# A change to a kernel

A Trainium2 kernel in raw Bass. Each change is traced through the code before it is run; then its result is given, and at the end why.

## The inputs

From the reference program:

~~~python
kernel_name = 'mk_decoder_postln_d1_seqx_r4_85ff9e'
~~~

The reference program's inputs, by name, type and shape:

~~~text
x: float32 [32, 128, 256]
ctx_1024: float32 [32, 128, 256]
L0_attn_W_in: float32 [1024, 256]
L0_attn_W_conv: float32 [512, 1, 4]
L0_attn_b_conv: float32 [512]
L0_attn_W_x: float32 [32, 512]
L0_attn_W_dt: float32 [512, 512]
L0_attn_b_dt: float32 [512]
L0_attn_W_out: float32 [256, 512]
L0_attn_A_log: float32 [512, 16]
L0_attn_D: float32 [512]
L0_xattn_w_q: float32 [256, 256]
L0_xattn_b_q: float32 [256]
L0_xattn_w_k: float32 [256, 256]
L0_xattn_b_k: float32 [256]
L0_xattn_w_v: float32 [256, 256]
L0_xattn_b_v: float32 [256]
L0_xattn_w_o: float32 [256, 256]
L0_xattn_b_o: float32 [256]
L0_ffn_w1: float32 [1024, 256]
L0_ffn_b1: float32 [1024]
L0_ffn_w2: float32 [256, 1024]
L0_ffn_b2: float32 [256]
~~~

## The kernel

This version passes the check below. Parts that the changes do not touch are left out, as marked.

~~~python
import concourse.bass as bass
from concourse import mybir
from contextlib import ExitStack
def decoder_layer(nc, xT_d, x_d, ctxT_d, w_inT_d, w_conv_d, b_conv_d, w_xT_d, w_dtT_d, b_dt_d, w_outT_d,
                  A_log_d, D_d, wq_d, bq_d, wk_d, bk_d, wv_d, bv_d, wo_d, bo_d, w1_d, b1_d, w2_d, b2_d,
                    out_d, x2_d, b_rows_d, wints_d):
    fp32, bf16 = mybir.dt.float32, mybir.dt.bfloat16
    ALU, ACT, AX = mybir.AluOpType, mybir.ActivationFunctionType, mybir.AxisListType
    SEQS, L, DM = x_d.shape
    P = 128
    KM = DM // P
    DI = w_dtT_d.shape[0]
    C = DI // P
    NS = A_log_d.shape[1]
    TAPS = w_conv_d.shape[1]
    B = 4
    TOK = B * L
    TILES = SEQS // B
    H, DH = 16, DM // 16
    HG = 4
    NG = H // HG
    HP = P // DH
    VW = DH + 1
    CT = 32
    FF = w1_d.shape[0]
    FC = FF // P
    PAD = TAPS - 1
    BG = 4
    N_CONSTS_V = 7
    NP = NS // 2
    LN_EPS = 1e-5
    Q_EPS = 1e-8
    BIG = 2.0 ** 60
    MAGIC = 1.5 * 2.0 ** 23
    MASKED = -4.0e9
    ctx = ExitStack()
    with ctx:
        def sb(name, shape, dt=fp32):
            return ctx.enter_context(nc.sbuf_tensor(name, shape, dt))
        def sem(name):
            return ctx.enter_context(nc.semaphore(name))
# ... lines 42 to 44 left out
        w_out = sb("w_out", [P, C, DM])
# ... lines 46 to 50 left out
        A = sb("A", [P, C, NS])
# ... lines 52 to 66 left out
        xres = sb("xres", [P, B, DM])
# ... lines 68 to 70 left out
        xg = sb("xg", [P, 2, C, 2, TOK])
# ... lines 72 to 82 left out
        r1 = xres
# ... lines 84 to 92 left out
        KB = sb("KB", [P, 2, KM, HP, L])
# ... lines 94 to 96 left out
        PT = sb("PT", [P, 2, HG, L])
# ... lines 98 to 146 left out
        bank = [ctx.enter_context(nc.psum_tensor(f"bank{i}", [P, 512], fp32)) for i in range(8)]
# ... lines 148 to 155 left out
        xres_in = sem("xres_in")
# ... lines 157 to 198 left out
        y_done = sem("y_done")
        wout_full = sem("wout_full")
        r1_done = sem("r1_done")
        ln_stats = [sem("ln1_stats"), sem("ln2_stats")]
        ln_mv = [sem("ln1_mv"), sem("ln2_mv")]
# ... lines 204 to 216 left out
        ot_full = sem("ot_full")
        ot_copied = sem("ot_copied")
        oq_full = sem("oq_full")
        rden_done = sem("rden_done")
# ... lines 221 to 258 left out
        class Tile:
            def __init__(self, r, k):
                self.r, self.k = r, k
                self.t = 2 * r + k
                self.half = r + k // 2
                self.slot = k % 2
            def next(self):
                return Tile(self.r, self.k + 1)
            def prev(self):
                return Tile(self.r, self.k - 1)
        def counted(eng, count):
            eng.reg_add(count, count, 1)
            return eng.snap(count)
        FIRST, LAST = Tile(0, 0), Tile(TILES // 2 - 1, 1)
        def main_loop(eng, step):
            step(FIRST, True, False)
            with eng.Fori(0, (TILES - 2) // 2) as r:
                for k in (1, 2):
                    step(Tile(r, k), True, True)
            step(LAST, False, True)
        def ffn_loop(eng, first_product, second_product):
            def chunks(g):
                for f in range(FC):
                    first_product(g, f)
            def sequences(g):
                for b in range(B):
                    second_product(g, b)
            chunks(FIRST)
            with eng.Fori(0, (TILES - 2) // 2) as r:
                for k in range(2):
                    chunks(Tile(r, k + 1))
                    sequences(Tile(r, k))
            chunks(LAST)
            sequences(LAST.prev())
            sequences(LAST)
        SLOTS = C * NS
        LEAD = 2
        FRONT_AT = (0, 11, 24, 33)
        FRONT_PIECES = 9
        KV_AT = {2: 0, 18: 1, 42: 2, 44: 3}
        DT_AT = (51, 3, 19, 35)
        DT_PIECES = 6
        B_AT = 46
        ATT_AT = (3, 14, 26, 37)
        ATT_PIECES = 27
        def front_pieces(p):
            return [(chunk, p - at) for chunk, at in enumerate(FRONT_AT) if 0 <= p - at < FRONT_PIECES]
        def dt_piece(p):
            for chunk, at in enumerate(DT_AT):
                if 0 <= p - at < DT_PIECES:
                    return chunk, p - at, chunk == 0
            return None
        def att_pieces(p):
            return [(b, p - at) for b, at in enumerate(ATT_AT) if 0 <= p - at < ATT_PIECES]
        def chunk_before(t, c):
            return (t, c - 1) if c else (t.prev(), C - 1)
        def ahead(t, p, has_next):
            c, n = divmod(p + LEAD, NS)
            if c < C:
                return t, c, n
            return (t.next(), 0, n) if has_next else None
        def rows(dram):
            return dram.rearrange("(k p) n -> p k n", p=P)
        WEIGHTS = [(w1raw, rows(w1_d)), (w2raw, rows(w2_d)), (w_in[:, :, :], rows(w_inT_d)),
                   (w_dt[:, :, :], rows(w_dtT_d)), (w_out[:, :, :], rows(w_outT_d)),
                   (w_xb[:, :, :], rows(w_xT_d)[:, :, NS:2 * NS]),
                   (cw[:, :, :], rows(w_conv_d)), (A[:, :, :], rows(A_log_d))]
        WEIGHTS += [(w_att[:, i, :, :], rows(w)) for i, w in enumerate((wq_d, wk_d, wv_d, wo_d))]
        WEIGHTS += [(dst[:, :], src) for dst, src in
                    ((cb, b_conv_d), (bdt, b_dt_d), (Dc, D_d), (bq, bq_d), (bk, bk_d), (b1, b1_d))]
        WEIGHTS += [(dst[:, :], src.partition_broadcast(P)) for dst, src in ((bv, bv_d), (bo, bo_d))]
        ALL_WEIGHTS = 16 * len(WEIGHTS)
        @block.sync
        def _(sp):
            def load_xT(f):
                sp.dma_start(xT[:, f.slot, :, :], rows(xT_d)[:, :, bass.ds(f.t * TOK, TOK)]).then_inc(xT_in[f.slot], 16)
            def load_ctx(f):
                sp.dma_start(ctxT[:, :, :], rows(ctxT_d)[:, :, bass.ds(f.t * TOK, TOK)]).then_inc(ctx_in, 16)
            def load_xres(f):
                sp.dma_start(xres[:, :, :], x_d.rearrange("s l d -> l s d")[:, bass.ds(f.t * B, B), :])\
                    .then_inc(xres_in, 16)
            def store_b(f):
                sp.wait_ge(b_copied, f.t + 1)
                sp.dma_start(b_rows_d[bass.ds(f.t, 1), :, :].rearrange("a n t -> (a n) t"), b_sb[:, :])\
                    .then_inc(b_stored, 16)
                sp.wait_ge(b_stored, 16 * (f.t + 1))
            def spread_b(f, g, first):
                if not first:
                    sp.wait_ge(u_done, NS * (C * f.t - 1) + BG * (g + 1))
                sp.dma_start(Bb[:, BG * g:BG * g + BG, :],
                             b_rows_d[bass.ds(f.t, 1), BG * g:BG * g + BG, :].rearrange("a n t -> (a n) t")
                             .partition_broadcast(P)).then_inc(b_spread[g], 16)
            def key_blocks(a, b, first=False):
                if b == 0:
                    sp.wait_ge(wq_stored, 16)
                    sp.wait_ge(kv_copied, C * a.t + C)
                    if first:
                        sp.wait_ge(blocks_zero, 1)
                if b >= 2 or not first:
                    sp.wait_ge(s_full, NG * (B * a.t + b - 1))
                for m in range(KM):
                    for h in range(HP):
                        sp.dma_start(KB[DH * h:DH * h + DH, b % 2, m, h, :],
                                     kT[DH * h:DH * h + DH, m, b * L:b * L + L]).then_inc(kb_in[b % 2], 16)
            def store_x2(a, b):
                sp.wait_ge(x2_done, B * a.t + b + 1)
                sp.dma_start(x2_d[bass.ds(B * a.t + b, 1), :, :].rearrange("a l d -> (a l) d"), x2[:, b % 2, :])\
                    .then_inc(x2_stored[b % 2], 16)
# ... lines 367 to 423 left out
            for b in range(2, B):
                store_x2(LAST, b)
            sp.wait_ge(s_full, NG * SEQS)
            sp.dma_start(wq_flat, wints_d).then_inc(wq_back, 16)
            for s in range(2):
                sp.wait_ge(x2_stored[s], 16 * SEQS // 2)
            sp.dma_start(x2all[:, SEQS - B:, :], x2_d.rearrange("s l d -> l s d")[:, SEQS - B:, :])\
                .then_inc(x2_back, 16)
            with sp.Fori(0, TILES // 2) as r:
                for k in range(2):
                    g = Tile(r, k)
                    sp.wait_ge(x3_done, B * g.t + B)
                    sp.dma_start(out_d.rearrange("s l d -> l s d")[:, bass.ds(B * g.t, B), :], x3[k])\
                        .then_inc(out_stored[k], 16)
            for s in range(2):
                sp.wait_ge(out_stored[s], 16 * TILES // 2)
        @block.gpsimd
        def _(pool):
            nc.gpsimd.memset(identf[:, :], 0.0).then_inc(consts, 1)
            nc.gpsimd.memset(mask[:, :, :], 0.0).then_inc(consts, 1)
            pool.wait_ge(consts, 2)
            nc.gpsimd.affine_select(out=identf[:, :], in_=identf[:, :], compare_op=ALU.not_equal, fill=1.0,
                                    base=0, pattern=[[-1, P]], channel_multiplier=1).then_inc(consts, 1)
            nc.gpsimd.affine_select(out=mask[:, :, :], in_=mask[:, :, :], compare_op=ALU.is_ge, fill=MASKED,
                                    base=0, pattern=[[0, HG], [-1, L]], channel_multiplier=1).then_inc(consts, 1)
            pool.wait_ge(consts, 4)
            nc.gpsimd.tensor_copy(identb[:, :], identf[:, :]).then_inc(consts, 1)
            def silu(f, chunk, has_prev):
                pool.wait_ge(sg_done, C * f.t + chunk + 1)
                if chunk == 0 and has_prev:
                    pool.wait_ge(wout_full, 2 * (f.t - 1))
                nc.gpsimd.tensor_tensor(xg[:, f.slot, chunk, :, :], zz[:, :, :], sg[:, :, :], ALU.mult)\
                    .then_inc(xg_done, 1)
            def dt_x(t, c):
                pool.wait_ge(dt_done, C * t.t + c + 1)
                nc.gpsimd.tensor_tensor(v[:, c % 2, :], dt[:, c % 2, :], xg[:, t.slot, c, 0, :], ALU.mult)\
                    .then_inc(v_done, 1)
            def drive(t, c, n, first=False):
                s = NS * (C * t.t + c) + n
                if n == 0:
                    pool.wait_ge(v_done, C * t.t + c + 1)
                if c == 0 and n % BG == 0:
                    pool.wait_ge(b_spread[n // BG], 16 * (t.t + 1))
                if not (first and c == 0 and n < 4):
                    pool.wait_ge(scan_done, s - 3)
                nc.gpsimd.tensor_tensor(u[:, n % 4, :], v[:, c % 2, :], Bb[:, n, :], ALU.mult).then_inc(u_done, 1)
            def x1_bias(a, b):
                pool.wait_ge(x1_done, B * a.t + b + 1)
                nc.gpsimd.tensor_tensor(x1b[:, b % 2, :], x1[:, :], bo[:, :], ALU.add).then_inc(x1b_done, 1)
            def step(t, has_next, has_prev):
                for p in range(SLOTS):
                    at = ahead(t, p, has_next)
                    if at:
                        drive(*at, first=not has_prev and at[0] is t)
                    if has_prev:
                        for b, piece in att_pieces(p):
                            if piece == 5:
                                x1_bias(t.prev(), b)
                    if has_next:
                        for chunk, piece in front_pieces(p):
                            if piece == 8:
                                silu(t.next(), chunk, has_prev)
                    at = dt_piece(p)
                    if at and at[1] == 5 and (has_next or not at[2]):
                        dt_x(t.next() if at[2] else t, at[0])
            pool.wait_ge(wq_copied, 8)
            pool.wait_ge(wq_stored, 16)
            nc.gpsimd.memset(KB[:, :, :, :, :], 0.0).then_inc(blocks_zero, 1)
            for c in range(C):
                silu(FIRST, c, False)
            dt_x(FIRST, 0)
            for n in range(LEAD):
                drive(FIRST, 0, n, first=True)
            main_loop(pool, step)
            for b in range(B):
                x1_bias(LAST, b)
            pool.wait_ge(run_max, TILES)
            nc.gpsimd.partition_all_reduce(g1, mxs[:, B:B + 1], P, bass.bass_isa.ReduceOp.max).then_inc(g1_done, 1)
            pool.wait_ge(hmax_done, 1)
            nc.gpsimd.partition_all_reduce(g2, hmax, P, bass.bass_isa.ReduceOp.max).then_inc(g2_done, 1)
            pool.wait_ge(b2q_done, 1)
            pool.wait_ge(x2_back, 16 * TILES)
            with pool.Fori(0, TILES) as g:
                pool.wait_ge(r3_done, B * g)
                nc.gpsimd.tensor_tensor(x2b, x2all[:, bass.ds(B * g, B), :],
                                        b2q.unsqueeze(1).to_broadcast([P, B, DM]), ALU.add).then_inc(x2b_done, 1)
        @block.scalar
        def _(act):
# ... lines 512 to 514 left out
            for i in range(8):
                act.wait_ge(wq_full, i + 1)
                src = bank[4 + i % 4][:, 0:KM * P].bitcast(bf16)
                if i < 4:
                    nc.scalar.copy(w1q[:, :, 2 * i * P:(2 * i + 2) * P], src.rearrange("p (k f) -> p k f", k=KM))\
                        .then_inc(wq_copied, 1)
                else:
                    nc.scalar.copy(w2q[:, 2 * (i - 4):2 * (i - 4) + 2, :], src.rearrange("p (f o) -> p f o", f=2))\
                        .then_inc(wq_copied, 1)
# ... lines 524 to 542 left out
            def b_copy(f):
                act.wait_ge(bp_full, f.t + 1)
                act.wait_ge(b_stored, 16 * f.t)
                nc.scalar.copy(b_sb[:, :], fb[0:NS, :]).then_inc(b_copied, 1)
            def dt_stage(t, c, piece, has_prev):
                j = C * t.t + c
                if piece == 1:
                    act.wait_ge(dtp_full, j + 1)
                    act.wait_ge(dt_done, j)
                    if c or has_prev:
                        act.wait_ge(y_done, j - 1)
                    nc.scalar.activation(e2[:, :], fb[:, :], ACT.Exp, bias=bdt[:, c:c + 1]).then_inc(dt_exp, 1)
                if piece == 3:
                    act.wait_ge(dt_cut, j + 1)
                    nc.scalar.activation(e2[:, :], e2[:, :], ACT.Ln, bias=1.0).then_inc(dt_ln, 1)
            def keys(t, m, has_prev):
                act.wait_ge(kv_full, C * t.t + KM + m + 1)
                if has_prev and m == 0:
                    for s in range(2):
                        act.wait_ge(kb_in[s], 16 * H * (B // 2) * t.t)
                nc.scalar.activation(kT[:, m, :], fb[:, :], ACT.Identity, bias=bk[:, m:m + 1])\
                    .then_inc(kv_copied, 1)
            def decay(t, c, n, first=False):
                s = NS * (C * t.t + c) + n
                if n == 0:
                    act.wait_ge(dt_done, C * t.t + c + 1)
                if not (first and c == 0 and n < 4):
                    act.wait_ge(scan_done, s - 3)
                nc.scalar.activation(dA[:, n % 4, :].rearrange("p (b l) -> p b l", b=B)[:, :, 1:],
                                     dt[:, c % 2, :].rearrange("p (b l) -> p b l", b=B)[:, :, 1:],
                                     ACT.Exp, scale=A[:, c, n:n + 1]).then_inc(dA_done, 1)
            def norm(which, i):
                act.wait_ge(ln_mv[which], i + 1)
                nc.scalar.activation(lv[which][:, :], mv[which][:, 1:2], ACT.Ln, bias=eps[:, :])\
                    .then_inc(ln_lv[which], 1)
                act.wait_ge(ln_lv[which], i + 1)
                nc.scalar.activation(rs[which][:, :], lv[which][:, :], ACT.Exp, scale=-0.5).then_inc(ln_rs[which], 1)
            def exps(i, g):
                act.wait_ge(max_done, NG * i + g + 1)
                for h in range(HG):
                    nc.scalar.activation(Pr[:, g % 2, h, :], sbank[g % 2][:, h * L:h * L + L], ACT.Exp,
                                         bias=nmax[:, g % 2, h:h + 1]).then_inc(exp_done, 1)
            def pt_copy(i, g):
                act.wait_ge(pt_full, NG * i + g + 1)
                nc.scalar.copy(PT[:, g % 2, :, :], pb[:, :].rearrange("p (h l) -> p h l", h=HG)).then_inc(pt_copied, 1)
            def ot_copy(i, g):
                act.wait_ge(ot_full, NG * i + g + 1)
                nc.scalar.copy(OTs[:, g, :], ob[:, 0:L]).then_inc(ot_copied, 1)
            def attention(a, b, n):
                i = B * a.t + b
                if n == 3:
                    norm(0, i)
                if n == 6:
                    act.wait_ge(x1T_full, i + 1)
                    nc.scalar.copy(x1T[:, :, :], pb[:, 0:KM * L].rearrange("p (k l) -> p k l", k=KM))\
                        .then_inc(x1T_copied, 1)
                if n == 8:
                    act.wait_ge(q_full, i + 1)
                    for m in range(KM):
                        nc.scalar.activation(qT[:, m, :], ob[:, m * L:m * L + L], ACT.Identity,
                                             bias=bq[:, m:m + 1], scale=float(DH) ** -0.5).then_inc(q_copied, 1)
                if 15 <= n < 15 + NG:
                    ot_copy(i, n - 15)
                if 13 <= n < 13 + NG:
                    pt_copy(i, n - 13)
                if 11 <= n < 11 + NG:
                    exps(i, n - 11)
                if n == 22:
                    act.wait_ge(ont_full, i + 1)
                    nc.scalar.copy(OnT, ab[:, 0:KM * L].rearrange("p (k l) -> p k l", k=KM))\
                        .then_inc(ont_copied, 1)
                if n == 25:
                    norm(1, i)
# ... lines 616 to 646 left out
            def xq_copy(g):
                act.wait_ge(xqt_full, g + 1)
                nc.scalar.copy(xqT[:, :, g * TOK:g * TOK + TOK],
                               bank[4 + g % 2][:, :].bitcast(bf16).rearrange("p (k t) -> p k t", k=KM))\
                    .then_inc(xqt_copied, 1)
# ... lines 652 to 662 left out
            def relu_h(g, f):
                i = FC * g.t + f
                act.wait_ge(h_full, i + 1)
                if f >= 2 or g is not FIRST:
                    act.wait_ge(hq_done, i - 1)
                nc.scalar.activation(hr[:, f % 2, :], bank[f % 4][:, :], ACT.Relu, bias=b1h[:, f:f + 1],
                                     scale=sc1h[:, f:f + 1]).then_inc(h_relu, 1)
            def norm3(g, b):
                i = B * g.t + b
                act.wait_ge(f_mv, i + 1)
                nc.scalar.activation(lv3[:, b:b + 1], mv3[:, 2 * b + 1:2 * b + 2], ACT.Ln, bias=eps[:, :])\
                    .then_inc(f_lv, 1)
                act.wait_ge(f_lv, i + 1)
                nc.scalar.activation(rs3[:, b:b + 1], lv3[:, b:b + 1], ACT.Exp, scale=-0.5).then_inc(f_rs, 1)
            ffn_loop(act, relu_h, norm3)
        @block.vector
        def _(dve):
# ... lines 680 to 684 left out
            def link(ins):
                links[0] += 1
                ins.then_inc(f_link, 1)
                dve.wait_ge(f_link, links[0])
            steps = [0]
            def wstep(ins):
                steps[0] += 1
                ins.then_inc(wq_step, 1)
                dve.wait_ge(wq_step, steps[0])
# ... lines 694 to 702 left out
            for raw, ints, steps_, recip, n_out, wide in ((w1raw, w1i, sw1, rw1, FC, DM), (w2raw, w2i, sw2, rw2, KM, FF)):
# ... lines 704 to 706 left out
                for o in range(n_out):
                    wstep(nc.vector.tensor_scalar(raw[:, o, :], raw[:, o, :], recip[:, o:o + 1], MAGIC, ALU.mult, ALU.add))
                wstep(nc.vector.tensor_scalar(raw, raw, MAGIC - 128.0, MAGIC + 127.0, ALU.max, ALU.min))
                wstep(nc.vector.tensor_scalar(ints, raw, MAGIC, None, ALU.subtract))
            def front(f, chunk, piece):
                j = C * f.t + chunk
                if 1 <= piece <= TAPS:
                    tap = TAPS - piece
                    if piece == 1:
                        dve.wait_ge(x_copied, j + 1)
                        dve.wait_ge(xg_done, j)
                    else:
                        dve.wait_ge(conv_step, TAPS * j + piece - 1)
                    acc = zz[:, 0, :].rearrange("p (b l) -> p b l", b=B)
                    src = pad[:, :, tap:tap + L]
                    if piece == 1:
                        ins = nc.vector.tensor_scalar(acc, src, cw[:, chunk, tap:tap + 1], cb[:, chunk:chunk + 1],
                                                      ALU.mult, ALU.add)
                    else:
                        ins = nc.vector.scalar_tensor_tensor(acc, src, cw[:, chunk, tap:tap + 1], acc,
                                                             ALU.mult, ALU.add)
                    ins.then_inc(conv_step, 1)
                if piece == 6:
                    dve.wait_ge(sg_exp, j + 1)
                    nc.vector.tensor_scalar(sg[:, :, :], sg[:, :, :], BIG, 0.0, ALU.min, ALU.max).then_inc(sg_cut, 1)
            def dt_stage(t, c, piece, has_prev):
                j = C * t.t + c
                if piece == 2:
                    dve.wait_ge(dt_exp, j + 1)
                    nc.vector.tensor_scalar(e2[:, :], e2[:, :], BIG, 0.0, ALU.min, ALU.max).then_inc(dt_cut, 1)
                if piece == 4:
                    dve.wait_ge(dt_ln, j + 1)
                    if has_prev or c >= 2:
                        dve.wait_ge(dA_done, NS * (j - 1))
                        dve.wait_ge(v_done, j - 1)
                    nc.vector.scalar_tensor_tensor(dt[:, c % 2, :], fb[:, :], bdt[:, c:c + 1], e2[:, :],
                                                   ALU.add, ALU.max).then_inc(dt_done, 1)
            def values(t, pair, has_prev):
                dve.wait_ge(kv_full, C * t.t + pair + 1)
                for i in range(2):
                    ins = nc.vector.tensor_tensor(Va[:, t.slot, 2 * pair + i, :, 0:DH],
                                                  fb[:, i * DM:i * DM + DM].rearrange("p (h d) -> p h d", h=H),
                                                  bv[:, :].rearrange("p (h d) -> p h d", h=H), ALU.add)
                ins.then_inc(kv_copied, 1)
            def scan(t, c, n, has_prev):
                s = NS * (C * t.t + c) + n
                if n % 2 and (has_prev or c or n > 1):
                    dve.wait_ge(pair_done, NP * (C * t.t + c) + n // 2)
                dve.wait_ge(dA_done, s + 1)
                dve.wait_ge(u_done, s + 1)
                dst = hodd[:, :] if n % 2 else he[:, n // 2 % 2, :]
                nc.vector.tensor_tensor_scan(dst, dA[:, n % 4, :], u[:, n % 4, :], 0.0, ALU.mult, ALU.add)\
                    .then_inc(scan_done, 1)
            def add_pair(t, c, k, has_prev):
                q = NP * (C * t.t + c) + k
                dve.wait_ge(scan_done, 2 * q + 2)
                if has_prev or c or k >= 4:
                    dve.wait_ge(sum_done, q - 3)
                nc.vector.tensor_tensor(hs[:, k % 4, :], hodd[:, :], he[:, k % 2, :], ALU.add).then_inc(pair_done, 1)
            def gate(t, c):
                j = C * t.t + c
                dve.wait_ge(sum_done, NP * j + NP)
                nc.vector.scalar_tensor_tensor(y1[:, :], xg[:, t.slot, c, 0, :], Dc[:, c:c + 1], ysum[:, :],
                                               ALU.mult, ALU.add).then_inc(y1_done, 1)
                dve.wait_ge(y1_done, j + 1)
                nc.vector.tensor_tensor(xg[:, t.slot, c, 1, :], y1[:, :], xg[:, t.slot, c, 1, :], ALU.mult)\
                    .then_inc(y_done, 1)
            def residual1(a, pair):
                dve.wait_ge(wout_full, 2 * a.t + pair + 1)
                if pair == 0:
                    dve.wait_ge(xres_in, 16 * (a.t + 1))
                nc.vector.tensor_tensor(r1[:, 2 * pair:2 * pair + 2, :],
                                        bank[pair][:, :].rearrange("p (s d) -> p s d", s=2),
                                        xres[:, 2 * pair:2 * pair + 2, :], ALU.add).then_inc(r1_done, 1)
            def norm(which, row):
                nc.vector.bn_stats(st[which][:, :], row).then_inc(ln_stats[which], 1)
                value = counted(dve, norms[which])
                dve.wait_ge(consts_v, N_CONSTS_V)
                dve.wait_ge(ln_stats[which], value)
                nc.vector.bn_aggr(mv[which][:, :], st[which][:, :]).then_inc(ln_mv[which], 1)
            def normed(which, i, dst, row, done):
                dve.wait_ge(ln_rs[which], i + 1)
                nc.vector.tensor_scalar(dst, row, mv[which][:, 0:1], rs[which][:, :], ALU.subtract, ALU.mult)\
                    .then_inc(done, 1)
            def attention(a, b, n):
                i = B * a.t + b
                if n in (1, 2) and b == 0:
                    residual1(a, n - 1)
                if n == 2:
                    if b == 0:
                        dve.wait_ge(r1_done, 2 * a.t + 2)
                    norm(0, r1[:, b, :])
                if n == 4:
                    if b:
                        dve.wait_ge(x1b_done, i)
                    normed(0, i, x1[:, :], r1[:, b, :], x1_done)
                if 10 <= n < 10 + NG:
                    g = n - 10
                    dve.wait_ge(s_full, NG * i + g + 1)
                    nc.vector.tensor_reduce(nmax[:, g % 2, :], sbank[g % 2][:, :].rearrange("p (h l) -> p h l", h=HG),
                                            AX.X, ALU.max, negate=True).then_inc(max_done, 1)
                if n == 20:
                    dve.wait_ge(oq_full, i + 1)
                    heads = ab[:, :].rearrange("p (h w) -> p h w", h=H)
                    nc.vector.reciprocal(rden[:, :].unsqueeze(2), heads[:, :, DH:DH + 1]).then_inc(rden_done, 1)
                    dve.wait_ge(rden_done, i + 1)
                    nc.vector.tensor_tensor(On.rearrange("p (h d) -> p h d", h=H), heads[:, :, 0:DH],
                                            rden[:, :].unsqueeze(2).to_broadcast([P, H, DH]), ALU.mult)\
                        .then_inc(on_done, 1)
                if n == 24:
                    dve.wait_ge(wo_full, i + 1)
                    dve.wait_ge(x1b_done, i + 1)
                    nc.vector.tensor_tensor(r2[:, b % 2, :], ab[:, 0:DM], x1b[:, b % 2, :], ALU.add).then_inc(r2_done, 1)
                    dve.wait_ge(r2_done, i + 1)
                    norm(1, r2[:, b % 2, :])
                if n == 26:
                    if b >= 2:
                        dve.wait_ge(x2_stored[b % 2], 16 * (2 * a.t + b // 2))
                    else:
                        dve.wait_ge(x2_stored[b % 2], 16 * (2 * a.t))
                    normed(1, i, x2[:, b % 2, :], r2[:, b % 2, :], x2_done)
                    dve.wait_ge(x2_done, i + 1)
                    nc.vector.tensor_reduce(mxs[:, b:b + 1], x2[:, b % 2, :], AX.X, ALU.max).then_inc(mx_done, 1)
                    if b == B - 1:
                        dve.wait_ge(mx_done, i + 1)
                        nc.vector.tensor_reduce(mxs[:, B:B + 1], mxs[:, :], AX.X, ALU.max).then_inc(run_max, 1)
            def step(t, has_next, has_prev):
                for p in range(SLOTS):
                    c, n = divmod(p, NS)
                    scan(t, c, n, has_prev)
                    if n % 2 == 0 and n:
                        add_pair(t, c, n // 2 - 1, has_prev)
                    if n == 0 and (c or has_prev):
                        add_pair(*chunk_before(t, c), NP - 1, True)
                    if n == 2 and (c or has_prev):
                        gate(*chunk_before(t, c))
                    if has_prev:
                        for b, piece in att_pieces(p):
                            attention(t.prev(), b, piece)
                    if p in KV_AT and KV_AT[p] < 2:
                        values(t, KV_AT[p], has_prev)
                    if has_next:
                        for chunk, piece in front_pieces(p):
                            front(t.next(), chunk, piece)
                    at = dt_piece(p)
                    if at and (has_next or not at[2]):
                        dt_stage(t.next() if at[2] else t, *at[:2], has_prev or at[2])
            for c in range(C):
                for piece in (1, 2, 3, 4, 6):
# ... lines 856 to 869 left out
            link(nc.vector.tensor_tensor(t8, b1[:, :], r8, ALU.mult))
            link(nc.vector.tensor_scalar(t8, t8, MAGIC, MAGIC, ALU.add, ALU.subtract))
            link(nc.vector.tensor_tensor(b1q, t8, sc1, ALU.mult))
            nc.vector.memset(onesf, 1.0).then_inc(sw2d_done, 1)
# ... lines 874 to 876 left out
            for g in range(TILES):
                dve.wait_ge(xr_relu, g + 1)
                nc.vector.tensor_scalar(xr, xr, 255.0, MAGIC, ALU.min, ALU.add).then_inc(xr_rnd, 1)
                if g:
                    dve.wait_ge(xqt_full, g)
                dve.wait_ge(xr_rnd, g + 1)
                nc.vector.tensor_scalar(xq, xr, MAGIC, None, ALU.subtract).then_inc(xq_done, 1)
            with dve.Fori(0, TILES) as g:
                for f in range(FC):
                    dve.wait_ge(hm_full, FC * g + f + 1)
                    nc.vector.tensor_reduce(hm[:, f, bass.ds(g, 1)], bank[f % 4][:, :], AX.X, ALU.max)\
                        .then_inc(hm_done, 1)
            dve.wait_ge(hm_done, FC * TILES)
            link(nc.vector.tensor_reduce(hx, hm, AX.X, ALU.max))
            link(nc.vector.tensor_tensor(hx, hx, sc1, ALU.mult))
            link(nc.vector.tensor_tensor(hx, hx, b1q, ALU.add))
            link(nc.vector.tensor_reduce(hmax, hx, AX.X, ALU.max))
            nc.vector.tensor_scalar(hmax, hmax, 0.0, None, ALU.max).then_inc(hmax_done, 1)
# ... lines 895 to 900 left out
            dve.wait_ge(sw2_full, 1)
            link(nc.vector.tensor_scalar(sc2, bank[5][:, 0:DM], s2, None, ALU.mult))
            link(nc.vector.reciprocal(r256, sc2))
            link(nc.vector.tensor_tensor(t256, b2, r256, ALU.mult))
            link(nc.vector.tensor_scalar(t256, t256, MAGIC, MAGIC, ALU.add, ALU.subtract))
            nc.vector.tensor_tensor(b2q, t256, sc2, ALU.mult).then_inc(b2q_done, 1)
            def round_h(g, f):
                i = FC * g.t + f
                if f == 0 and g is not FIRST:
                    dve.wait_ge(o_full, B * (g.t - 1))
                dve.wait_ge(h_relu, i + 1)
                nc.vector.tensor_scalar(hr[:, f % 2, :], hr[:, f % 2, :], 255.0, MAGIC, ALU.min, ALU.add)\
                    .then_inc(h_rnd, 1)
                dve.wait_ge(h_rnd, i + 1)
                nc.vector.tensor_scalar(hq[:, g.slot, f, :], hr[:, f % 2, :], MAGIC, None, ALU.subtract)\
                    .then_inc(hq_done, 1)
            def output(g, b):
# ... lines 918 to 921 left out
                dve.wait_ge(o_full, i + 1)
                nc.vector.tensor_tensor(r3[:, b, :], bank[6 + b % 2][:, 0:DM], sc2, ALU.mult).then_inc(o_scaled, 1)
                dve.wait_ge(o_scaled, i + 1)
                nc.vector.tensor_tensor(r3[:, b, :], r3[:, b, :], x2b[:, b, :], ALU.add).then_inc(r3_done, 1)
                dve.wait_ge(r3_done, i + 1)
                nc.vector.bn_stats(st3[:, 6 * b:6 * b + 6], r3[:, b, :]).then_inc(f_stats, 1)
# ... lines 928 to 931 left out
            def rows_out(g, b):
                i = B * g.t + b
                dve.wait_ge(f_rs, i + 1)
                nc.vector.tensor_scalar(x3[g.slot][:, b, :], r3[:, b, :], mv3[:, 2 * b:2 * b + 1], rs3[:, b:b + 1],
                                        ALU.subtract, ALU.mult).then_inc(x3_done, 1)
            def output_step(g, b):
                output(g, b)
                if b:
                    rows_out(g, b - 1)
                if b == B - 1:
                    rows_out(g, b)
                    dve.wait_ge(out_stored[1 - g.slot], 16 * (g.prev().half + 1))
            ffn_loop(dve, round_h, output_step)
        @block.tensor
        def _(pe):
            mm = nc.tensor.matmul
            pe.wait_ge(consts, 5)
            pe.wait_ge(consts_v, N_CONSTS_V)
            pe.wait_ge(weights, ALL_WEIGHTS)
            pe.wait_ge(wq_step, 2 * 5 + FC + KM)
            for i in range(8):
                if i >= 4:
                    pe.wait_ge(wq_copied, i - 3)
                dst = bank[4 + i % 4][:, 0:KM * P].bitcast(bf16)
                for k in range(KM):
                    for f in range(2):
                        if i < 4:
                            ins = nc.tensor.transpose(dst[:, (2 * k + f) * P:(2 * k + f + 1) * P],
                                                      w1i[:, 2 * i + f, k * P:k * P + P], identb[:, :])
                        else:
                            c = 2 * (i - 4) + f
                            ins = nc.tensor.transpose(dst[:, (2 * f + k) * P:(2 * f + k + 1) * P],
# ... lines 964 to 966 left out
            def x_half(f, chunk):
                if chunk == 0:
                    pe.wait_ge(xT_in[f.slot], 16 * (f.half + 1))
                for k in range(KM):
                    ins = mm(fb[:, :], w_in[:, k, chunk * P:chunk * P + P], xT[:, f.slot, k, :],
                             start=k == 0, stop=k == KM - 1)
                ins.then_inc(xp_full, 1)
            def res_half(f, chunk):
                pe.wait_ge(x_copied, C * f.t + chunk + 1)
                for k in range(KM):
                    ins = mm(fb[:, :], w_in[:, k, DI + chunk * P:DI + chunk * P + P], xT[:, f.slot, k, :],
                             start=k == 0, stop=k == KM - 1)
                ins.then_inc(rp_full, 1)
            def keys_values(t, i):
                if i == 0:
                    pe.wait_ge(ctx_in, 16 * (t.t + 1))
                if i < 2:
                    for s in range(2):
                        b = 2 * i + s
                        for k in range(KM):
                            ins = mm(fb[:, s * DM:s * DM + DM], ctxT[:, k, b * L:b * L + L], w_att[:, 2, k, :],
                                     start=k == 0, stop=k == KM - 1)
                else:
                    m = i - 2
                    for k in range(KM):
                        ins = mm(fb[:, :], w_att[:, 1, k, m * P:m * P + P], ctxT[:, k, :],
                                 start=k == 0, stop=k == KM - 1)
                ins.then_inc(kv_full, 1)
            def b_proj(f):
                pe.wait_ge(xg_done, C * f.t + C)
                for k in range(C):
                    ins = mm(fb[0:NS, :], w_xb[:, k, :], xg[:, f.slot, k, 0, :], start=k == 0, stop=k == C - 1)
                ins.then_inc(bp_full, 1)
            def dt_proj(t, c):
                for k in range(C):
                    ins = mm(fb[:, :], w_dt[:, k, c * P:c * P + P], xg[:, t.slot, k, 0, :],
                             start=k == 0, stop=k == C - 1)
                ins.then_inc(dtp_full, 1)
            def add_states(t, c, k, has_prev):
                q = NP * (C * t.t + c) + k
                pe.wait_ge(pair_done, q + 1)
                if k == 0 and (has_prev or c):
                    pe.wait_ge(y1_done, C * t.t + c)
                mm(ysum[:, :], identf[:, :], hs[:, k % 4, :], start=k == 0, stop=k == NP - 1).then_inc(sum_done, 1)
            def out_proj(a, pair):
                if pair == 0:
                    pe.wait_ge(y_done, C * a.t + C)
                    pe.wait_ge(pt_copied, NG * B * a.t)
                else:
                    pe.wait_ge(ot_copied, NG * B * a.t)
                for s in range(2):
                    b = 2 * pair + s
                    for k in range(C):
                        ins = mm(bank[pair][:, s * DM:s * DM + DM], xg[:, a.slot, k, 1, b * L:b * L + L],
                                 w_out[:, k, :], start=k == 0, stop=k == C - 1)
                ins.then_inc(wout_full, 1)
            def scores(b, i, half_i, g):
                if g == 0:
                    pe.wait_ge(q_copied, KM * i + KM)
                    pe.wait_ge(kb_in[b % 2], 16 * H * half_i)
                if g >= 2:
                    pe.wait_ge(exp_done, HG * (NG * i + g - 1))
                m, half = g // 2, g % 2
                mm(sbank[g % 2][:, :], qT[:, m, :], KB[:, b % 2, m, HG * half:HG * half + HG, :], start=True, stop=False)
                mm(sbank[g % 2][:, :], identb[:, :], mask[:, :, :], start=False, stop=True).then_inc(s_full, 1)
            def transpose_exps(i, g):
                pe.wait_ge(exp_done, HG * (NG * i + g + 1))
                if g:
                    pe.wait_ge(pt_copied, NG * i + g)
                for h in range(HG):
                    ins = nc.tensor.transpose(pb[:, h * L:h * L + L], Pr[:, g % 2, h, :], identf[:, :])
                ins.then_inc(pt_full, 1)
            def weigh_values(a, b, i, g):
                pe.wait_ge(pt_copied, NG * i + g + 1)
                if g:
                    pe.wait_ge(ot_copied, NG * i + g)
                for h in range(HG):
                    ins = mm(ob[CT * h:CT * h + VW, 0:L], Va[:, a.slot, b, HG * g + h, :], PT[:, g % 2, h, :],
                             start=True, stop=True)
                ins.then_inc(ot_full, 1)
            def attention(a, b, n):
                i = B * a.t + b
                if n == 0 and b == 0:
                    for pair in range(2):
                        out_proj(a, pair)
                if n == 5:
                    pe.wait_ge(x1_done, i + 1)
                    if b == 0:
                        pe.wait_ge(r1_done, 2 * a.t + 2)
                    else:
                        pe.wait_ge(pt_copied, NG * i)
                    for k in range(KM):
                        ins = nc.tensor.transpose(pb[:, k * L:k * L + L], x1[:, k * P:k * P + P], identf[:, :])
                    ins.then_inc(x1T_full, 1)
                if n == 7:
                    pe.wait_ge(x1T_copied, i + 1)
                    if b:
                        pe.wait_ge(ot_copied, NG * i)
                    for m in range(KM):
                        for k in range(KM):
                            ins = mm(ob[:, m * L:m * L + L], w_att[:, 0, k, m * P:m * P + P], x1T[:, k, :],
                                     start=k == 0, stop=k == KM - 1)
                    ins.then_inc(q_full, 1)
                if 14 <= n < 14 + NG:
                    weigh_values(a, b, i, n - 14)
                if 12 <= n < 12 + NG:
                    transpose_exps(i, n - 12)
                if 9 <= n < 9 + NG:
                    scores(b, i, 2 * a.t + b // 2 + 1, n - 9)
                if n == 19:
                    pe.wait_ge(ot_copied, NG * i + NG)
                    pe.wait_ge(r2_done, i)
                    for g in range(NG):
                        ins = nc.tensor.transpose(ab[:, g * L:g * L + L], OTs[:, g, :], identf[:, :])
                    ins.then_inc(oq_full, 1)
                if n == 21:
                    pe.wait_ge(on_done, i + 1)
                    for k in range(KM):
                        ins = nc.tensor.transpose(ab[:, k * L:k * L + L], On[:, k * P:k * P + P], identf[:, :])
                    ins.then_inc(ont_full, 1)
                if n == 23:
                    pe.wait_ge(ont_copied, i + 1)
                    for k in range(KM):
                        ins = mm(ab[:, 0:DM], OnT[:, k, :], w_att[:, 3, k, :], start=k == 0, stop=k == KM - 1)
                    ins.then_inc(wo_full, 1)
            def front_bank_free(t, p, has_next):
                used = []
                if has_next:
                    used += [(at + k, ("x", "res")[k], chunk) for chunk, at in enumerate(FRONT_AT) for k in range(2)]
                    used += [(B_AT, "B", 0), (DT_AT[0], "dt", 0)]
                used += [(at, "kv", i) for at, i in KV_AT.items()]
                used += [(DT_AT[c], "dt", c) for c in range(1, C)]
                before = sorted(x for x in used if x[0] < p)
                if not before:
# ... lines 1101 to 1103 left out
                if kind == "x":
                    pe.wait_ge(x_copied, C * t.next().t + i + 1)
                elif kind == "res":
                    pe.wait_ge(res_copied, C * t.next().t + i + 1)
                elif kind == "kv":
                    pe.wait_ge(kv_copied, C * t.t + i + 1)
                elif kind == "B":
                    pe.wait_ge(b_copied, t.t + 2)
                else:
                    pe.wait_ge(dt_done, C * t.t + i + 1)
            def step(t, has_next, has_prev):
                for p in range(SLOTS):
                    c, n = divmod(p, NS)
                    if n % 2 and n > 1:
                        add_states(t, c, n // 2 - 1, has_prev)
                    if n == 1 and (c or has_prev):
                        add_states(*chunk_before(t, c), NP - 1, True)
                    if has_prev:
                        for b, piece in att_pieces(p):
                            attention(t.prev(), b, piece)
                    if has_next:
                        for chunk, piece in front_pieces(p):
# ... lines 1126 to 1128 left out
                            if piece == 1:
                                res_half(t.next(), chunk)
                    if p in KV_AT:
                        front_bank_free(t, p, has_next)
                        keys_values(t, KV_AT[p])
                    if p == B_AT and has_next:
                        front_bank_free(t, p, has_next)
                        b_proj(t.next())
                    at = dt_piece(p)
                    if at and at[1] == 0 and (has_next or not at[2]):
                        front_bank_free(t, p, has_next)
                        dt_proj(t.next() if at[2] else t, at[0])
            for c in range(C):
                if c:
# ... lines 1143 to 1155 left out
            for g in range(TILES):
                pe.wait_ge(xq_done, g + 1)
                if g >= 2:
                    pe.wait_ge(xqt_copied, g - 1)
                dst = bank[4 + g % 2][:, :].bitcast(bf16).rearrange("p (k t) -> p k t", k=KM)
                for b in range(B):
                    for k in range(KM):
# ... lines 1163 to 1165 left out
            pe.wait_ge(xqt_copied, TILES)
            mm(bank[5][:, 0:DM], onesf, sw2d, start=True, stop=True).then_inc(sw2_full, 1)
            def products(dst, g, f, full):
                for k in range(KM):
                    ins = mm(dst[:, :], w1q[:, k, f * P:f * P + P], xqT[:, k, bass.ds(g * TOK, TOK)],
                             start=k == 0, stop=k == KM - 1)
                ins.then_inc(full, 1)
            def tile_max(g, first):
                for f in range(FC):
                    if not (first and f < 4):
                        pe.wait_ge(hm_done, FC * g + f - 3)
                    products(bank[f % 4], g, f, hm_full)
# ... lines 1178 to 1182 left out
            def first_products(g, f):
                if f >= 4 or g is not FIRST:
                    pe.wait_ge(h_relu, FC * g.t + f - 3)
                products(bank[f % 4], g.t, f, h_full)
            def second_products(g, b):
                if b == 0:
                    pe.wait_ge(hq_done, FC * g.t + FC)
                if b >= 2:
                    pe.wait_ge(o_scaled, B * g.t + b - 1)
                else:
                    pe.wait_ge(o_scaled, B * g.t)
                for f in range(FC):
                    ins = mm(bank[6 + b % 2][:, 0:DM], hq[:, g.slot, f, b * L:b * L + L], w2q[:, f, :],
                             start=f == 0, stop=f == FC - 1)
                ins.then_inc(o_full, 1)
            ffn_loop(pe, first_products, second_products)
def kernel(x, ctx_1024, L0_attn_W_in, L0_attn_W_conv, L0_attn_b_conv, L0_attn_W_x, L0_attn_W_dt, L0_attn_b_dt,
# ... lines 1200 to 1206 left out
    S, L, D = x.shape
    def cols(a):
        return np.asarray(a).reshape(-1, 128).T
# ... lines 1210 to 1220 left out
    for name, a in by_name.items():
        a = np.ascontiguousarray(a)
        arrays["in_" + name] = a
        args.append(nc.dram_tensor("in_" + name, a.shape, _mybir.dt.from_np(a.dtype), kind="ExternalInput").ap())
    f32 = _mybir.dt.float32
    args.append(nc.dram_tensor("out", (S, L, D), f32, kind="ExternalOutput").ap())
    args.append(nc.dram_tensor("x2_rows", (S, L, D), f32, kind="Internal").ap())
    args.append(nc.dram_tensor("b_rows", (S // 4, 16, 4 * L), f32, kind="Internal").ap())
    args.append(nc.dram_tensor("wq_int", (128, 4096), _mybir.dt.bfloat16, kind="Internal").ap())
# ... lines 1230 to 1233 left out
~~~

## The check

Each version is built for the chip and then run in the instruction-level simulator with its race detector on. The run must end, and the outputs must be finite and agree with the reference within bounds. A version can fail by a data race, a semaphore race, a deadlock, NaN or inf, wrong values, a read of memory that it has not written, or a refusal by the build. The simulator fills memory that was never written with NaN and refuses most reads of bytes that still belong to an earlier tile.

## Change 1, to the kernel above

~~~diff
--- before.py
+++ after.py
@@ -293,12 +293,12 @@
             sequences(LAST)
         SLOTS = C * NS
         LEAD = 2
-        FRONT_AT = (0, 11, 24, 33)
+        FRONT_AT = (0, 12, 24, 32)
         FRONT_PIECES = 9
-        KV_AT = {2: 0, 18: 1, 42: 2, 44: 3}
-        DT_AT = (51, 3, 19, 35)
+        KV_AT = {2: 0, 18: 1, 44: 2, 46: 3}
+        DT_AT = (51, 7, 19, 34)
         DT_PIECES = 6
-        B_AT = 46
+        B_AT = 42
         ATT_AT = (3, 14, 26, 37)
         ATT_PIECES = 27
         def front_pieces(p):
@@ -451,7 +451,7 @@
             def silu(f, chunk, has_prev):
                 pool.wait_ge(sg_done, C * f.t + chunk + 1)
                 if chunk == 0 and has_prev:
-                    pool.wait_ge(wout_full, 2 * (f.t - 1))
+                    pool.wait_ge(wout_full, B * (f.t - 1))
                 nc.gpsimd.tensor_tensor(xg[:, f.slot, chunk, :, :], zz[:, :, :], sg[:, :, :], ALU.mult)\
                     .then_inc(xg_done, 1)
             def dt_x(t, c):
@@ -771,13 +771,12 @@
                 dve.wait_ge(y1_done, j + 1)
                 nc.vector.tensor_tensor(xg[:, t.slot, c, 1, :], y1[:, :], xg[:, t.slot, c, 1, :], ALU.mult)\
                     .then_inc(y_done, 1)
-            def residual1(a, pair):
-                dve.wait_ge(wout_full, 2 * a.t + pair + 1)
-                if pair == 0:
+            def residual1(a, b):
+                dve.wait_ge(wout_full, B * a.t + b + 1)
+                if b == 0:
                     dve.wait_ge(xres_in, 16 * (a.t + 1))
-                nc.vector.tensor_tensor(r1[:, 2 * pair:2 * pair + 2, :],
-                                        bank[pair][:, :].rearrange("p (s d) -> p s d", s=2),
-                                        xres[:, 2 * pair:2 * pair + 2, :], ALU.add).then_inc(r1_done, 1)
+                nc.vector.tensor_tensor(r1[:, b, :], bank[b % 2][:, 0:DM], xres[:, b, :],
+                                        ALU.add).then_inc(r1_done, 1)
             def norm(which, row):
                 nc.vector.bn_stats(st[which][:, :], row).then_inc(ln_stats[which], 1)
                 value = counted(dve, norms[which])
@@ -790,11 +789,11 @@
                     .then_inc(done, 1)
             def attention(a, b, n):
                 i = B * a.t + b
-                if n in (1, 2) and b == 0:
+                if 1 <= n <= B and b == 0:
                     residual1(a, n - 1)
                 if n == 2:
                     if b == 0:
-                        dve.wait_ge(r1_done, 2 * a.t + 2)
+                        dve.wait_ge(r1_done, B * a.t + 2)
                     norm(0, r1[:, b, :])
                 if n == 4:
                     if b:
@@ -1008,17 +1007,17 @@
                 if k == 0 and (has_prev or c):
                     pe.wait_ge(y1_done, C * t.t + c)
                 mm(ysum[:, :], identf[:, :], hs[:, k % 4, :], start=k == 0, stop=k == NP - 1).then_inc(sum_done, 1)
-            def out_proj(a, pair):
-                if pair == 0:
+            def out_proj(a, b):
+                if b == 0:
                     pe.wait_ge(y_done, C * a.t + C)
                     pe.wait_ge(pt_copied, NG * B * a.t)
+                elif b == 1:
+                    pe.wait_ge(ot_copied, NG * B * a.t)
                 else:
-                    pe.wait_ge(ot_copied, NG * B * a.t)
-                for s in range(2):
-                    b = 2 * pair + s
-                    for k in range(C):
-                        ins = mm(bank[pair][:, s * DM:s * DM + DM], xg[:, a.slot, k, 1, b * L:b * L + L],
-                                 w_out[:, k, :], start=k == 0, stop=k == C - 1)
+                    pe.wait_ge(r1_done, B * a.t + b - 1)
+                for k in range(C):
+                    ins = mm(bank[b % 2][:, 0:DM], xg[:, a.slot, k, 1, b * L:b * L + L],
+                             w_out[:, k, :], start=k == 0, stop=k == C - 1)
                 ins.then_inc(wout_full, 1)
             def scores(b, i, half_i, g):
                 if g == 0:
@@ -1046,13 +1045,12 @@
                 ins.then_inc(ot_full, 1)
             def attention(a, b, n):
                 i = B * a.t + b
-                if n == 0 and b == 0:
-                    for pair in range(2):
-                        out_proj(a, pair)
+                if n < B and b == 0:
+                    out_proj(a, n)
                 if n == 5:
                     pe.wait_ge(x1_done, i + 1)
                     if b == 0:
-                        pe.wait_ge(r1_done, 2 * a.t + 2)
+                        pe.wait_ge(r1_done, B * a.t + 3)
                     else:
                         pe.wait_ge(pt_copied, NG * i)
                     for k in range(KM):
@@ -1062,6 +1060,8 @@
                     pe.wait_ge(x1T_copied, i + 1)
                     if b:
                         pe.wait_ge(ot_copied, NG * i)
+                    else:
+                        pe.wait_ge(r1_done, B * a.t + B)
                     for m in range(KM):
                         for k in range(KM):
                             ins = mm(ob[:, m * L:m * L + L], w_att[:, 0, k, m * P:m * P + P], x1T[:, k, :],
~~~

### Trace

**Step 1, the hunks.**
- Constants: FRONT_AT becomes (0,12,24,32), KV_AT {2,18,44,46}, DT_AT (51,7,19,34), B_AT 42. They move work sharing `fb`, `zz`, `sg`, `e2`, `dt`, `v`.
- `silu`: the wait on `wout_full` is scaled by B instead of 2.
- DVE `residual1`: four per-sequence adds from `bank[b % 2]`, columns 0:DM; `r1_done` rises by 4 per tile.
- DVE `attention`: residuals at n = 1..4; the n == 2 wait becomes B*a.t + 2.
- PE `out_proj`: one sequence per call, with a new `r1_done` wait for b >= 2.
- PE `attention`: calls at n = 0..3; n == 5 waits B*a.t + 3; n == 7 gains a wait for B*a.t + B.

**Step 2, uses of fb in order.** C = 4 and NS = 16 follow from the input shapes, and SLOTS = 64 from them. PE slots are x0 0, res0 1, kv0 2, dt1 7, x1 12, res1 13, kv1 18, dt2 19, x2 24, res2 25, x3 32, res3 33, dt3 34, B 42, kv2 44, kv3 46, dt0 51. None collide. `front_bank_free` sorts this list, though its selection of the predecessor is partly left out. At 12 the predecessor is dt1, hence `dt_done` 4t+2, supplied by DVE piece 4 at slot 11. At 42 it is dt3, with DVE at slot 38. At 44 it is B, hence `b_copied` t+2. At 46 and 51 it is kv2 and kv3, released by `keys`. With has_next false, the list is 2, 7, 18, 19, 34, 44, 46; slot 44 waits for dt3. The tables themselves move the waits with the work.

**Step 3, is dt ready for its consumers?** `ahead` starts chunk c at slot 16c - 2, so chunks 1, 2, 3 start at 14, 30, 46. Pool's `dt_x` is piece 5: 12, 24, 39. Each precedes the `drive` that waits `v_done`. DVE writes dt at 11, 23, 38. Slot reuse for c = 3 waits `dA_done` NS*(4t+2) and `v_done` 4t+2; those decays and products belong to slots up to 29. For c = 1 the wait is `dA_done` NS*4t, the previous tile's last decay. No engine waits on its own future.

**Step 4, e2 against the gates.** ACT piece 1 waits `y_done` j-1. For c = 1 at slot 8 that is 4t, given by the gate at DVE slot 2. For c = 2 at 20 it is 4t+1, gate at slot 18. For c = 3 at 35 it is 4t+2, gate at slot 34. That gate waits `sum_done`, produced by PE at slot 33, before PE's dt3. The move from 35 to 34 leaves just enough program order: PE 33, DVE 34, ACT 35. The suspected cycle does not form.

**Step 5, chunk 3 begins at slot 32, where chunk 2 has piece 8.** Could zz or sg be overwritten early? DVE piece 1 of chunk 3 is at 33 and waits `xg_done` j = 4f+3, so silu of chunk 2 is complete. Pool issues that silu at 32. PE piece 0 touches only fb. ACT's copies into pad and zz are left out; they lie in unchanged helpers, and `conv_step` and `xg_done` counts keep their meaning.

**Step 6, B before the keys.** `b_proj` waits `xg_done` 4f+4; silu of chunk 3 is Pool slot 40, DVE's cut is 38, so slot 42 can be met. `b_copy` waits `b_stored` 16*f.t, an earlier tile's store. ACT's exact slot for it is left out. `keys` waits `kb_in` 16*H*2*t: the last block of tile t-1 needs `s_full` for its sequence 1, PE slot 26, well before 44. `spread_b` waits for `u_done` of the current tile's last chunk, up to Pool slot 61; the next tile's first drive is at 62. Completion of the spread needs no later Pool instruction.

**Step 7, out_proj counts.** Take a.t = 0: values 1..4 of `wout_full`. Residual b waits b+1. PE b = 2 overwrites bank 0 after `r1_done` 1, the add that read bank 0; b = 3 overwrites bank 1 after `r1_done` 2. For a.t = 5: `wout_full` 21..24, `r1_done` waits 21 and 22. At the start `pt_copied` 16a and `ot_copied` 16a free the banks before b = 0 and b = 1. The later waits show pb and ob in those banks: n == 5 waits 4a+3, covering sequence 2's read of bank 0; n == 7 waits 4a+4, covering sequence 3's read of bank 1. The Trainium skill's page on PSUM calls for guarding by bank, and each alternate pair (PE in one bank, DVE in the other) keeps to that.

Each group starts with k == 0 and only one group is in a bank at a time, so the skill's zero-region rule clears nothing live. The operands are 256 fp32 columns, and DVE reads a single PSUM input with xres in SBUF, which is legal.

**Step 8, can the ping-pong deadlock?** PE: out_proj 0..3 at slots 3, 4, 5, 6. DVE residuals: 4, 5, 6, 7. PE slot 5 needs DVE slot 4; PE slot 6 needs DVE slot 5. DVE slot 7 needs PE slot 6. PE `add_states` at 3, 5, 7 needs `add_pair` of DVE slots 2, 4, 6. DVE's norm at slot 5 follows residual 1 in the same call, so `r1_done` 4a+2 is reachable. ACT's norm at slot 6 and `normed` at DVE 7 come before PE n == 5 at slot 8. Every arrow points to an earlier slot, or earlier within a slot.

**Step 9, same-engine read of r1 rows 2 and 3.** The DVE waits only to 4a+2 directly, and the skill's VectorE page says its DRAIN does not make a read-after-write safe. Is row 2 ordered before `bn_stats` at b = 2, slot 28? DVE passed `s_full` 16a+1 at slot 13. That increment is by a PE matmul issued after PE's n == 7 wait for `r1_done` 4a+4. Thus rows 2 and 3 have completed, transitively. Row 1 is covered by the 4a+2 wait, and row 0 likewise. The normed reads come later still. A serial tail per sequence would keep the same chain; the tail is left out.

**Step 10, xg reuse.** silu of f, chunk 0, overwrites the slot of tile f-2. All four projections of that tile bring `wout_full` to 4*(f-1), exactly `B * (f.t - 1)`. For f = 2 that is 4. PE reaches it at slot 6, Pool asks at 8. The other side of r1, the next xres load, has its wait left out; the last reader of xres is still `normed`, whose `x1_done` count is unchanged.

**Step 11, weighing.** No fault follows from the printed lines. The riskiest new access is the DVE read of r1 rows 2 and 3 without a direct wait, closed by PE's `pe.wait_ge(r1_done, B * a.t + B)` followed by `s_full`. Next is bank reuse, closed by `pe.wait_ge(r1_done, B * a.t + b - 1)`. What remains uncertain is unseen users of `wout_full` or `r1_done` and ACT's slot placement. The forecast is a pass.

Verdict before the run: it passes the check (chance of passing: 85 in 100).

### Result

The version passed the check.

## Why change 1 passed

A near version failed with a data race:

~~~text
PsumBankConflict: PSUM bank conflict (core 0): DVE READ(bank0) and the earlier PE WRITE(bank0) both use PSUM bank 0, partitions 0-31, and nothing orders them: the earlier instruction is PE instruction #153 and engine DVE is only synchronized with PE instructions through #149.
Prior Instruction I-8436 :  PE Matmult out=[dt.float32@bank0_set+256:[[512, 128], [1, 256]]] in=[dt.float32@w_out_set+768:[[1024, 128], [1, 256]], dt.float32@xg_set+3712:[[8192, 128], [1, 128]]] start_tensor_calc=False stop_tensor_calc=True tile_size=(128, 128) tile_position=(0, 0)  update:S[wout_full]++1
[cut]
~~~

From that version to this one:

~~~diff
--- before.py
+++ after.py
@@ -776,5 +776,5 @@
                 if b == 0:
                     dve.wait_ge(xres_in, 16 * (a.t + 1))
-                nc.vector.tensor_tensor(r1[:, b, :], bank[b // 2][:, b % 2 * DM:b % 2 * DM + DM], xres[:, b, :],
+                nc.vector.tensor_tensor(r1[:, b, :], bank[b % 2][:, 0:DM], xres[:, b, :],
                                         ALU.add).then_inc(r1_done, 1)
             def norm(which, row):
@@ -1012,8 +1012,10 @@
                     pe.wait_ge(y_done, C * a.t + C)
                     pe.wait_ge(pt_copied, NG * B * a.t)
-                if b == 2:
+                elif b == 1:
                     pe.wait_ge(ot_copied, NG * B * a.t)
+                else:
+                    pe.wait_ge(r1_done, B * a.t + b - 1)
                 for k in range(C):
-                    ins = mm(bank[b // 2][:, b % 2 * DM:b % 2 * DM + DM], xg[:, a.slot, k, 1, b * L:b * L + L],
+                    ins = mm(bank[b % 2][:, 0:DM], xg[:, a.slot, k, 1, b * L:b * L + L],
                              w_out[:, k, :], start=k == 0, stop=k == C - 1)
                 ins.then_inc(wout_full, 1)
@@ -1049,5 +1051,5 @@
                     pe.wait_ge(x1_done, i + 1)
                     if b == 0:
-                        pe.wait_ge(r1_done, B * a.t + 2)
+                        pe.wait_ge(r1_done, B * a.t + 3)
                     else:
                         pe.wait_ge(pt_copied, NG * i)
~~~

The riskiest point is `residual1` starting after each sequence while PE runs the next projection. `bank[b % 2][:, 0:DM]` puts adjacent sequences in different banks. `pe.wait_ge(r1_done, B * a.t + b - 1)` holds sequence 2 until the bank 0 read is done (`r1_done` 4a+1) and sequence 3 until the bank 1 read is done (4a+2).

The near version used `bank[b // 2]` with column halves, so sequences 0 and 1 shared bank 0. DVE, released by `wout_full` at 4a+1, read columns from 0 while PE wrote the half at 256. The message prints that write, `bank0_set+256`. It says DVE is synchronized through PE #149 while the write is #153, a gap equal to the C = 4 matmuls of one sequence. The pair is therefore likely sequence 0's read against sequence 1's projection. Disjoint columns do not help: the rule, from both the message and the Trainium skill's PSUM page, is per bank and quadrant. The earlier kernel read only after both sequences of a bank were projected.

The move to `bank[b % 2]` makes sequence 2 the last reader of bank 0, and the n == 5 wait of 4a+3 covers it before the x1 transposes. The n == 7 wait of 4a+4 covers bank 1.

The trace in hindsight. The forecast was right. Step 7 decided it: bank parity and the `r1_done` waits separate PE and DVE by bank. Step 8 showed that these waits form no cycle, and step 9 traced rows 2 and 3 through `s_full` 16a+1. Step 2 rests on the partly left-out `front_bank_free`. Steps 5, 6 and 10 rest in part on left-out ACT placement and the left-out wait of the `xres` load. Step 9 leaves aside the left-out end of the kernel, and step 7 infers from the later waits that `pb` and `ob` share banks 0 and 1. The run ended correctly without a reported race, which settles these doubts for the simulator; on the chip, not run.

To carry over. When a PSUM consumer is made to start after each sub-result instead of after the pair, check which bank the next matmul writes, since disjoint columns of one bank still conflict. Then recount the waits that free each bank for its next user.
